# A change to a kernel

A Trainium2 kernel in raw Bass. Each change is traced through the code before it is run; then its result is given, and at the end why.

## The inputs

From the reference program:

~~~python
kernel_name = 'mk_dlrm_tower_d1_rec_r8_b8f143'
~~~

The reference program's inputs, by name, type and shape:

~~~text
dense_ctx: float32 [2048, 16]
ids: int32 [2048, 39]
tbl_0: float32 [1000, 32]
tbl_1: float32 [125000, 32]
tbl_2: float32 [12500, 32]
tbl_3: float32 [12500, 32]
tbl_4: float32 [1000, 32]
tbl_5: float32 [1250, 32]
tbl_6: float32 [1000, 32]
tbl_7: float32 [1000, 32]
tbl_8: float32 [12500, 32]
tbl_9: float32 [1000, 32]
tbl_10: float32 [1000, 32]
tbl_11: float32 [1000, 32]
tbl_12: float32 [1250, 32]
tbl_13: float32 [125000, 32]
tbl_14: float32 [1000, 32]
tbl_15: float32 [1000, 32]
tbl_16: float32 [125000, 32]
tbl_17: float32 [1250, 32]
tbl_18: float32 [125000, 32]
tbl_19: float32 [1250, 32]
tbl_20: float32 [1250, 32]
tbl_21: float32 [125000, 32]
tbl_22: float32 [125000, 32]
tbl_23: float32 [12500, 32]
tbl_24: float32 [1000, 32]
tbl_25: float32 [12500, 32]
tbl_26: float32 [1000, 32]
tbl_27: float32 [125000, 32]
tbl_28: float32 [1250, 32]
tbl_29: float32 [1000, 32]
tbl_30: float32 [1000, 32]
tbl_31: float32 [1000, 32]
tbl_32: float32 [1250, 32]
tbl_33: float32 [1000, 32]
tbl_34: float32 [1250, 32]
tbl_35: float32 [1250, 32]
tbl_36: float32 [1250, 32]
tbl_37: float32 [1000, 32]
tbl_38: float32 [12500, 32]
W_top1: float32 [757, 512]
b_top1: float32 [512]
W_top2: float32 [512, 256]
b_top2: float32 [256]
W_top3: float32 [256, 1]
L0_rec_w: float32 [32, 741, 32]
~~~

## The kernel

This version passes the check below.

~~~python
import numpy as np
import concourse.bass as bass
from concourse import mybir
from contextlib import ExitStack
P = 128
F = 39
D = 32
B = 2048
NB = 512
NT = B // NB
TPG = NB // P
C = P // D
NG = -(-F // C)
DENSE = 16
H1, H2 = 512, 256
PAIRS = F * (F - 1) // 2
HG, HOT = 7, 3
HP, HK = 125, 8
def fields_in(g):
    return min(C, F - C * g)
HOT_SLICES = {1: (0, (8, 10, 8, 8)), 2: (1, (8, 8, 8)), 7: (0, (10, 8, 8, 8)), 8: (0, (10, 8, 10, 10))}
HOT_CHUNKS = sorted(HOT_SLICES)
def gathered(g):
    return HOT_SLICES[g][0] if g in HOT_SLICES else fields_in(g)
def slices_of(g):
    return max(HOT_SLICES[g][1])
def slice_fields(g, k):
    return [x for x, n in enumerate(HOT_SLICES[g][1]) if n > k]
HOT_COLS = {}
HOT_ROWS = {}
HOT_FIELD_COLS = 0
HOT_TABLE_ROWS = 0
for g in HOT_CHUNKS:
    HOT_COLS[g] = HOT_FIELD_COLS
    HOT_FIELD_COLS += TPG * len(HOT_SLICES[g][1])
    for x, n in enumerate(HOT_SLICES[g][1]):
        HOT_ROWS[g, x] = HOT_TABLE_ROWS
        HOT_TABLE_ROWS += n
SLICES_PER_TILE = sum(slices_of(g) for g in HOT_CHUNKS)
UNITS = [(j // C, gi, j) for j in range(F) for gi in range(j // C + 1) if C * gi < j]
NU = len(UNITS)
FIRST = [min(u for u in range(NU) if UNITS[u][0] == g) for g in range(NG)] + [NU]
UPS = 2
NS = NU // UPS
UPB = 4
NBAT = NU // UPB
SPB = UPB // UPS
UPT = P // C
NZ = -(-(PAIRS + DENSE) // P)
def place_sums():
    free = [(t, v % 4, C * (v // 4)) for t in range(NZ) for v in range(UPT)
            if not (t == NZ - 1 and v % 4 == 0 and C * (v // 4) < DENSE)]
    places, rest = [], []
    for g, gi, j in UNITS:
        n = min(C, j - C * gi)
        rest = [r for r in rest if not free or r[0][0] == free[0][0]]
        fits = sorted((r for r in rest if r[1] >= n), key=lambda r: r[1]) if n < C else []
        if fits:
            (tile, quad, row), room = fits[0]
            rest.remove(fits[0])
        else:
            (tile, quad, row), room = free.pop(0), C
        places.append((tile, quad, row))
        if room > n:
            rest.append(((tile, quad, row + n), room - n))
    return places
PLACES = place_sums()
SELW = 2 * D - 1
ER = 4
PW = 8
NPW = NU // PW
WR = 6
ES = 3
OS = 3
PR = 4
XE = 4
TURNS = ((4, 0, 2), (5, 0, 7), (6, 0, 13), (7, 0, 15), (8, 0, 22), (9, 0, 33), (0, 1, 34), (1, 1, 35), (2, 1, 40), (3, 1, 47))
SLICES_PER_BATCH = 2
STACKS = ((4, 0, 4), (5, 0, 9), (6, 0, 14), (7, 0, 21), (8, 0, 28), (9, 0, 36), (0, 1, 37), (1, 1, 44))
STACKS_EARLY = ((2, 0, 0), (3, 0, 1))
PREPS = {-1: (0, 1), 0: (2,), 3: (3,), 11: (4,), 19: (5,), 27: (6,)}
PREP_UNITS = [(0, 8)] + [(8 + 32 * k, 40 + 32 * k) for k in range(6)]
SPLIT_LAG = 1
MLP_BATCHES = [b for b in range(3, NBAT) if not (15 <= b < 20 or 22 <= b < 27 or 35 <= b < 44)]
MLP_BATCHES_LAST = [b for b in range(3, 40) if not (15 <= b < 20 or 22 <= b < 27)]
FIRST_ORDER = (0, 1, 2, 3)
def process_order():
    order = [(0, g) for g in FIRST_ORDER]
    for t in range(NT):
        order += [(t + nxt, g) for g, nxt, b in TURNS if t + nxt < NT]
    return order
ORDER = process_order()
POS = {c: n for n, c in enumerate(ORDER)}
GATHERED = [c for c in ORDER if gathered(c[1])]
GPOS = {c: n for n, c in enumerate(GATHERED)}
LOOKED = [c for c in ORDER if c[1] in HOT_SLICES]
LPOS = {c: n for n, c in enumerate(LOOKED)}
LOOK_BEFORE = {c: sum(slices_of(x[1]) for x in LOOKED[:n]) for n, c in enumerate(LOOKED)}
def rows_count(c):
    n = GPOS[c]
    return sum(16 * TPG * gathered(GATHERED[x][1]) for x in range(n % ER, n + 1, ER))
TAKES = {}
for g, nxt, b in TURNS:
    if g in HOT_SLICES:
        for k in range(slices_of(g)):
            TAKES.setdefault(b + k // SLICES_PER_BATCH, []).append((g, nxt, k))
MLP = ([(1, m, k) for m in range(H1 // P) for k in range(NZ)]
       + [(2, m, k) for m in range(H2 // P) for k in range(H1 // P)]
       + [(3, 0, k) for k in range(H2 // P)])
LAYER_INPUTS = {1: NZ, 2: H1 // P, 3: H2 // P}
ITEM = {(1, m): m for m in range(H1 // P)} | {(2, m): H1 // P + m for m in range(H2 // P)} | {(3, 0): H1 // P + H2 // P}
NI = len(ITEM)
def mlp_pieces(batch, last):
    batches = MLP_BATCHES_LAST if last else MLP_BATCHES
    if batch not in batches:
        return []
    x = batches.index(batch)
    n = len(batches)
    return MLP[len(MLP) * x // n:len(MLP) * (x + 1) // n]
def ends_tile(tile):
    return max(u for u in range(NU) if PLACES[u][0] == tile)
OPENS = {u for u in range(NU) if PLACES[u][:2] not in [p[:2] for p in PLACES[:u]]}
CLOSES = {u for u in range(NU) if PLACES[u][:2] not in [p[:2] for p in PLACES[u + 1:]]}
OPENS_TILE = {u for u in OPENS if PLACES[u][0] not in [p[0] for p in PLACES[:u]]}
EARLY = {b: [(m, k) for m in range(2) for k in range(NZ - 1) if b == 40 + 5 * m + k] for b in range(40, NBAT)}
def tower(nc, tables, ids, hot_ids, hot_rows, dense, w, w1, b1, w2, b2, w3, sel_in, ident_in, y):
    F32, F32R, I32 = mybir.dt.float32, mybir.dt.float32r, mybir.dt.int32
    F16, BF16 = mybir.dt.float16, mybir.dt.bfloat16
    ALU, ACT = mybir.AluOpType, mybir.ActivationFunctionType
    with ExitStack() as ctx:
        def sb(name, shape, dt=F32):
            return ctx.enter_context(nc.sbuf_tensor(name, shape, dt))
        def sem(name):
            return ctx.enter_context(nc.semaphore(name))
        w4 = sb("w4", [P, WR, PW * P], F32R)
        eT = sb("eT", [P, NG + XE, NB])
        e_rows = sb("e_rows", [P, ER, TPG, P])
        parts = sb("parts", [P, 2, 2, NB], F32R)
        e4 = sb("e4", [P, ES, C, NB], F32R)
        prod = sb("prod", [P, PR, UPS, NB])
        zT = sb("zT", [P, 2, NZ, NB])
        h1 = sb("h1", [P, H1 // P, NB])
        w1s = sb("w1s", [P, NZ, H1])
        w2s = sb("w2s", [P, H1 // P, H2])
        w3s = sb("w3s", [P, H2 // P])
        b1s = sb("b1s", [P, H1 // P])
        b2s = sb("b2s", [P, H2 // P])
        tb = sb("tb", [P, 3, HOT_TABLE_ROWS * D], BF16)
        hot_idx = sb("hot_idx", [P, 2, C * NB], F16)
        one_hot = sb("one_hot", [P, OS, C * NB], BF16)
        idx = sb("idx", [P, NT, F * TPG], I32)
        ids16 = sb("ids16", [P, 2, P], F16)
        sel = sb("sel", [P, SELW])
        ident = sb("ident", [P, P])
        dense_g = sb("dense_g", [P, NT, TPG, DENSE])
        row8 = sb("row8", [P, HK])
        row10 = sb("row10", [P, 10])
        h2 = zT[:, :, NZ - H2 // P:NZ, :]
        y_sb = h1[0:1, 0, :]
        zroom = zT[:, 1, :, :].rearrange("p k n -> p (k n)")
        hroom = h1[:, :, :].rearrange("p m n -> p (m n)")
        w_in_room = hroom[:, 0:2 * NB]
        w_hi_room = hroom[:, 2 * NB:4 * NB].bitcast(F32R)
        ids_f = prod[:, 0, :, :].rearrange("p u n -> p (u n)")[:, 0:NT * HOT_FIELD_COLS]
        def table_room(g):
            first, rows = HOT_ROWS[g, 0], sum(HOT_SLICES[g][1])
            if g == HOT_CHUNKS[-1]:
                first = 0
            return zroom[0:HP, first * D:(first + rows) * D]
        def table_part(g, part):
            first, rows = HOT_ROWS[g, 0], sum(HOT_SLICES[g][1])
            return tb[0:HP, part, first * D:(first + rows) * D]
        scratch = nc.dram_tensor("scratch", (NT, NG, C, 2, D, NB), F32, kind="Internal").ap()
        w_parts = nc.dram_tensor("w_parts", (2, D, NU * P), F32, kind="Internal").ap()
        hot16 = nc.dram_tensor("hot16", (NT * HOT_FIELD_COLS, P), F16, kind="Internal").ap()
        u_ps = ctx.enter_context(nc.psum_tensor("u_ps", [P, 2, UPS, NB], F32))
        z_ps = ctx.enter_context(nc.psum_tensor("z_ps", [P, 2, NB], F32))
        t_ps = ctx.enter_context(nc.psum_tensor("t_ps", [P, NB], F32))
        m_ps = ctx.enter_context(nc.psum_tensor("m_ps", [P, NB], F32))
        end_ps = [m_ps[:, :], t_ps[:, :], u_ps[:, 0, 0, :], u_ps[:, 0, 1, :],
                  u_ps[:, 1, 0, :], u_ps[:, 1, 1, :], z_ps[:, 0, :]]
        s_idx = sem("s_idx")
        s_ident = sem("s_ident")
        s_row8 = sem("s_row8")
        s_sel = sem("s_sel")
        s_dense = sem("s_dense")
        s_mlpw = sem("s_mlpw")
        s_idf = sem("s_idf")
        s_idt = sem("s_idt")
        s_id16 = sem("s_id16")
        s_hot16 = sem("s_hot16")
        s_row = sem("s_row")
        s_table = [sem(f"s_table{g}") for g in HOT_CHUNKS]
        s_thi = sem("s_thi")
        s_tres = sem("s_tres")
        s_tmid = sem("s_tmid")
        s_tlo = sem("s_tlo")
        s_wraw = sem("s_wraw")
        s_whi = sem("s_whi")
        s_wlo = sem("s_wlo")
        s_wout = sem("s_wout")
        s_w4 = [sem(f"s_w4{r}") for r in range(WR)]
        s_rows = [sem(f"s_rows{r}") for r in range(ER)]
        s_tp = sem("s_tp")
        s_eh = sem("s_eh")
        s_et = sem("s_et")
        s_el = sem("s_el")
        s_scr = [sem(f"s_scr{r}") for r in range(2)]
        s_e4 = [sem(f"s_e4{r}") for r in range(ES)]
        s_pad = sem("s_pad")
        s_hidx = [sem(f"s_hidx{r}") for r in range(2)]
        s_hot = sem("s_hot")
        s_look = sem("s_look")
        s_u = sem("s_u")
        s_mul = sem("s_mul")
        s_red = sem("s_red")
        s_zc = sem("s_zc")
        s_m = sem("s_m")
        s_mc = sem("s_mc")
        s_y = sem("s_y")
        def chunk_no(t, g):
            return NG * t + g
        def e_slot(t, g):
            return NG + g if t % 2 and g < XE else g
        def step_after(t, g):
            return NS * t + -(-FIRST[g + 1] // UPS)
        block = ctx.enter_context(nc.Block())
        @block.gpsimd
        def _(pool):
            pool.wait_ge(s_idx, 16)
            for c in GATHERED:
                t, g = c
                r = GPOS[c] % ER
                if GPOS[c] >= ER:
                    pool.wait_ge(s_tp, GPOS[c] - ER + 1)
                for q in range(gathered(g)):
                    f = C * g + q
                    for n in range(TPG):
                        pool.indirect_dma_start(
                            e_rows[:, r, n, D * q:D * q + D], None, tables[f],
                            bass.IndirectOffsetOnAxis(ap=idx[:, t, f * TPG + n:f * TPG + n + 1], axis=0),
                        ).then_inc(s_rows[r], 16)
        @block.sync
        def _(sp):
            def load_weights(k):
                a, b = PREP_UNITS[k]
                n = (b - a) * D
                if k > 0:
                    sp.wait_ge(s_wout, 32 * k)
                sp.dma_start(w_in_room[:, 0:n], w[:, a * P:b * P].rearrange("a (s n) -> a s n", s=C)).then_inc(s_wraw, 16)
            def store_weights(k):
                a, b = PREP_UNITS[k]
                n = (b - a) * D
                sp.wait_ge(s_whi, k + 1)
                sp.dma_start(w_parts[0][:, a * P:b * P].rearrange("a (s n) -> a s n", s=C),
                             w_hi_room[:, 0:n].bitcast(F32)).then_inc(s_wout, 16)
                sp.wait_ge(s_wlo, k + 1)
                sp.dma_start(w_parts[1][:, a * P:b * P].rearrange("a (s n) -> a s n", s=C),
                             w_in_room[:, 0:n]).then_inc(s_wout, 16)
            def bring_piece(t, p):
                n = NPW * t + p
                if n >= NPW * NT:
                    return
                if t == 0:
                    prep = [k for k, (a, b) in enumerate(PREP_UNITS) if a <= PW * p < b][0]
                    sp.wait_ge(s_wout, 32 * (prep + 1))
                if n >= WR:
                    sp.wait_ge(s_u, (n - WR + 1) * PW // UPS)
                for r in range(4):
                    sp.dma_start(w4[D * r:D * r + D, n % WR, :].bitcast(F32),
                                 w_parts[r // 2][:, PW * P * p:PW * P * (p + 1)]).then_inc(s_w4[n % WR], 16)
            def load_table(g):
                if g == HOT_CHUNKS[-1]:
                    sp.wait_ge(s_tlo, 2)
                room = table_room(g)
                for x, n in enumerate(HOT_SLICES[g][1]):
                    at = HOT_ROWS[g, x] - HOT_ROWS[g, 0]
                    sp.dma_start(room[:, at * D:(at + n) * D], tables[C * g + HOT_SLICES[g][0] + x].rearrange("(p k) c -> p (k c)", k=n)
                                 ).then_inc(s_table[HOT_CHUNKS.index(g)], 16)
            def load_hot_indices(c):
                t, g = c
                n = LPOS[c]
                if n >= 2:
                    before = LOOKED[n - 2]
                    sp.wait_ge(s_hot, LOOK_BEFORE[before] + slices_of(before[1]))
                cols = len(HOT_SLICES[g][1]) * TPG
                first = t * HOT_FIELD_COLS + HOT_COLS[g]
                src = hot16[first:first + cols, :].rearrange("(o c) p -> o (c p)", o=1).broadcast_to([HP, cols * P])
                sp.dma_start(hot_idx[0:HP, n % 2, 0:cols * P], src).then_inc(s_hidx[n % 2], 16)
            def store_parts(c):
                t, g = c
                n = POS[c]
                rows = D * fields_in(g)
                here = scratch[t, g, 0:fields_in(g)]
                sp.wait_ge(s_eh, n + 1)
                sp.dma_start(here[:, 0], parts[0:rows, n % 2, 0, :].bitcast(F32)).then_inc(s_scr[n % 2], 16)
                sp.wait_ge(s_el, n + 1)
                sp.dma_start(here[:, 1], parts[0:rows, n % 2, 1, :].bitcast(F32)).then_inc(s_scr[n % 2], 16)
            def stack_chunk(c):
                t, g = c
                n = chunk_no(t, g)
                nj = fields_in(g)
                if n >= ES:
                    sp.wait_ge(s_u, step_after((n - ES) // NG, (n - ES) % NG))
                sp.wait_ge(s_scr[POS[c] % 2], 32 * (POS[c] // 2 + 1))
                for r in range(2):
                    sp.dma_start(e4[2 * D * r:2 * D * (r + 1), n % ES, 0:nj, :].bitcast(F32),
                                 scratch[t, g, 0:nj].rearrange("j h a n -> (h a) j n")).then_inc(s_e4[n % ES], 16)
            sp.dma_start(idx[:, :, :], ids.rearrange("t p n -> p t n")).then_inc(s_idx, 16)
            sp.dma_start(ident[:, :], ident_in).then_inc(s_ident, 16)
            load_table(1)
            load_weights(0)
            sp.dma_start(row8[:, :], hot_rows).then_inc(s_row8, 16)
            load_table(2)
            sp.dma_start(sel[:, :], sel_in).then_inc(s_sel, 16)
            sp.wait_ge(s_id16, 1)
            for half in range(2):
                rows = NT * HOT_FIELD_COLS // 2
                sp.dma_start(hot16[half * rows:(half + 1) * rows, :], ids16[0:rows, half, :]).then_inc(s_hot16, 16)
            sp.wait_ge(s_hot16, 32)
            load_hot_indices((0, 1))
            load_hot_indices((0, 2))
            load_table(7)
            store_weights(0)
            load_weights(1)
            bring_piece(0, 0)
            sp.dma_start(dense_g[:, :, :, :], dense.rearrange("t p n d -> p t (n d)").rearrange("p t (n d) -> p t n d", d=DENSE)).then_inc(s_dense, 16)
            store_parts((0, 0))
            stack_chunk((0, 0))
            store_weights(1)
            load_weights(2)
            for p in range(1, 5):
                bring_piece(0, p)
            load_table(8)
            for g in (1, 2):
                store_parts((0, g))
                stack_chunk((0, g))
            store_parts((0, 3))
            for dst, src in ((w1s[:, :, :], w1), (w2s[:, :, :], w2), (w3s[:, :], w3), (b1s[:, :], b1), (b2s[:, :], b2)):
                sp.dma_start(dst, src).then_inc(s_mlpw, 16)
            for t in range(NT):
                for b in range(NBAT):
                    if t == 0 and b in PREPS:
                        for k in PREPS[b]:
                            store_weights(k)
                            if k + 1 < len(PREP_UNITS):
                                load_weights(k + 1)
                    for g, nxt, at in TURNS:
                        done = at + (slices_of(g) - 1) // SLICES_PER_BATCH if g in HOT_SLICES else at
                        if done == b - 1 and t + nxt < NT:
                            store_parts((t + nxt, g))
                    for g, nxt, at in (STACKS_EARLY if t else ((3, 0, 1),)):
                        if at == b:
                            stack_chunk((t + nxt, g))
                    for g, nxt, at in STACKS:
                        if at == b and t + nxt < NT:
                            stack_chunk((t + nxt, g))
                    if b * UPB % PW == 0:
                        p = b * UPB // PW + WR - 1
                        bring_piece(t + p // NPW, p % NPW)
                    for c in LOOKED[2:]:
                        at = [(x, at) for x, nxt, at in TURNS if x == c[1] and c[0] - nxt == t]
                        if at and at[0][1] - 3 == b:
                            load_hot_indices(c)
        @block.tensor
        def _(pe):
            def transpose_ids():
                pe.wait_ge(s_idf, 1)
                pe.wait_ge(s_ident, 16)
                rows = NT * HOT_FIELD_COLS // 2
                for half in range(2):
                    last = nc.tensor.transpose(m_ps[0:rows, half * P:half * P + P], ids_f[:, half * rows:(half + 1) * rows], ident[:, :])
                last.then_inc(s_idt, 1)
            def turn(c):
                pe.wait_ge(s_rows[GPOS[c] % ER], rows_count(c))
                if POS[c] > 0:
                    pe.wait_ge(s_et, POS[c])
                n = D * gathered(c[1])
                for b in range(TPG):
                    last = nc.tensor.transpose(t_ps[0:n, b * P:b * P + P], e_rows[:, GPOS[c] % ER, b, 0:n], ident[:, :])
                last.then_inc(s_tp, 1)
            def look_up(c, k):
                t, g = c
                if k == 0 and POS[c] > 0:
                    pe.wait_ge(s_et, POS[c])
                if k == 0 and t == 0:
                    pe.wait_ge(s_tlo, HOT_CHUNKS.index(g) + 1)
                n = LOOK_BEFORE[c] + k
                pe.wait_ge(s_hot, n + 1)
                q0, sizes = HOT_SLICES[g]
                for part in range(3):
                    for here, x in enumerate(slice_fields(g, k)):
                        col = (HOT_ROWS[g, x] + k) * D
                        last = nc.tensor.matmul(t_ps[D * (q0 + x):D * (q0 + x + 1), :], tb[0:HP, part, col:col + D],
                                                one_hot[0:HP, n % OS, here * NB:(here + 1) * NB],
                                                start=k == 0 and part == 0, stop=k == sizes[x] - 1 and part == 2,
                                                skip_group_check=True)
                last.then_inc(s_look, 1)
            def interact(t, n):
                s = NS * t + n
                if s >= 2:
                    pe.wait_ge(s_mul, s - 1)
                slots = [e_slot(t, UNITS[UPS * n + i][1]) for i in range(UPS)]
                for i in range(UPS):
                    u = UPS * n + i
                    g, gi, j = UNITS[u]
                    if u in FIRST:
                        c = chunk_no(t, g)
                        pe.wait_ge(s_e4[c % ES], 32 * (c // ES + 1))
                    if u % PW == 0:
                        p = NPW * t + u // PW
                        pe.wait_ge(s_w4[p % WR], 64 * (p // WR + 1))
                    place = i if slots[0] <= slots[1] else 1 - i
                    p = NPW * t + u // PW
                    last = nc.tensor.matmul(u_ps[:, s % 2, place, :], w4[:, p % WR, (u % PW) * P:(u % PW + 1) * P],
                                            e4[:, chunk_no(t, g) % ES, j - C * g, :], start=True, stop=True)
                last.then_inc(s_u, 1)
            def add_dense(t):
                bank = (NZ * t + NZ - 1) % 2
                pe.wait_ge(s_dense, 16)
                for b in range(TPG):
                    nc.tensor.matmul(z_ps[0:DENSE, bank, b * P:b * P + P], dense_g[:, t, b, :],
                                     ident[:, :], start=False, stop=False, skip_group_check=True)
            def reduce(t, batch):
                pe.wait_ge(s_mul, NS * t + SPB * (batch + 1))
                if batch == NBAT - 1:
                    add_dense(t)
                for n in range(SPB * batch, SPB * (batch + 1)):
                    slots = [e_slot(t, UNITS[UPS * n + i][1]) for i in range(UPS)]
                    for i in range(UPS):
                        u = UPS * n + i
                        tile, quad, row = PLACES[u]
                        z = NZ * t + tile
                        if u in OPENS_TILE and z >= 2:
                            pe.wait_ge(s_zc, z - 1)
                        place = i if slots[0] <= slots[1] else 1 - i
                        last = nc.tensor.matmul(z_ps[D * quad:D * quad + D, z % 2, :],
                                                sel[:, D - 1 - row:2 * D - 1 - row], prod[:, (NS * t + n) % PR, place, :],
                                                start=u in OPENS, stop=u in CLOSES, skip_group_check=True)
                    last.then_inc(s_red, 1)
            def mlp_piece(t, layer, m, k):
                if (layer, m, k) == (1, 0, 0):
                    pe.wait_ge(s_mlpw, 16 * 5)
                    pe.wait_ge(s_zc, NZ * (t + 1))
                elif k == 0:
                    pe.wait_ge(s_mc, NI * t + ITEM[layer, m])
                stop = k == LAYER_INPUTS[layer] - 1
                if layer == 1:
                    last = nc.tensor.matmul(m_ps[:, :], w1s[:, k, m * P:m * P + P], zT[:, t % 2, k, :], start=k == 0, stop=stop)
                elif layer == 2:
                    last = nc.tensor.matmul(m_ps[:, :], w2s[:, k, m * P:m * P + P], h1[:, k, :], start=k == 0, stop=stop)
                else:
                    last = nc.tensor.matmul(m_ps[0:1, :], w3s[:, k:k + 1], h2[:, t % 2, k, :], start=k == 0, stop=stop)
                if stop:
                    last.then_inc(s_m, 1)
            def early_piece(t, m, k):
                if (m, k) == (0, 0):
                    pe.wait_ge(s_mc, NI * t)
                if (m, k) == (1, 0):
                    pe.wait_ge(s_et, len(ORDER))
                pe.wait_ge(s_zc, NZ * t + k + 1)
                nc.tensor.matmul(end_ps[m], w1s[:, k, m * P:m * P + P], zT[:, t % 2, k, :], start=k == 0, stop=False)
            def finish(t):
                pe.wait_ge(s_mul, NS * (t + 1))
                for m in (2, 3):
                    for k in range(NZ - 1):
                        if k == NZ - 2:
                            pe.wait_ge(s_zc, NZ * t + NZ - 1)
                        nc.tensor.matmul(end_ps[m], w1s[:, k, m * P:m * P + P], zT[:, t % 2, k, :], start=k == 0, stop=False)
                reduce(t, NBAT - 1)
                pe.wait_ge(s_zc, NZ * (t + 1))
                for m in range(H1 // P):
                    nc.tensor.matmul(end_ps[m], w1s[:, NZ - 1, m * P:m * P + P], zT[:, t % 2, NZ - 1, :],
                                     start=False, stop=True).then_inc(s_m, 1)
                for k in range(H1 // P):
                    pe.wait_ge(s_mc, NI * t + k + 1)
                    for m in range(H2 // P):
                        last = nc.tensor.matmul(end_ps[ITEM[2, m]], w2s[:, k, m * P:m * P + P], h1[:, k, :],
                                                start=k == 0, stop=k == H1 // P - 1)
                        if k == H1 // P - 1:
                            last.then_inc(s_m, 1)
                for k in range(H2 // P):
                    pe.wait_ge(s_mc, NI * t + ITEM[2, k] + 1)
                    last = nc.tensor.matmul(end_ps[ITEM[3, 0]][0:1, :], w3s[:, k:k + 1], h2[:, t % 2, k, :],
                                            start=k == 0, stop=k == H2 // P - 1)
                last.then_inc(s_m, 1)
            transpose_ids()
            pe.wait_ge(s_sel, 16)
            for g in FIRST_ORDER:
                if gathered(g):
                    turn((0, g))
                if g in HOT_SLICES:
                    for k in range(slices_of(g)):
                        look_up((0, g), k)
            for t in range(NT):
                for b in range(NBAT):
                    pieces = mlp_pieces(b, t == NT - 1) if t else []
                    for x in range(SPB):
                        interact(t, SPB * b + x)
                        for piece in pieces[len(pieces) * x // SPB:len(pieces) * (x + 1) // SPB]:
                            mlp_piece(t - 1, *piece)
                    if b:
                        reduce(t, b - 1)
                    elif t:
                        reduce(t - 1, NBAT - 1)
                    for g, nxt, at in TURNS:
                        if at == b and gathered(g) and t + nxt < NT:
                            turn((t + nxt, g))
                    for g, nxt, k in TAKES.get(b, ()):
                        if t + nxt < NT:
                            look_up((t + nxt, g), k)
                    if t == NT - 1:
                        for m, k in EARLY.get(b, ()):
                            early_piece(t, m, k)
            finish(NT - 1)
        @block.scalar
        def _(act):
            def take_chunk(c):
                t, g = c
                n = POS[c]
                rows = D * fields_in(g)
                if n >= 2:
                    act.wait_ge(s_scr[n % 2], 32 * (n // 2))
                if g in HOT_SLICES:
                    act.wait_ge(s_look, LOOK_BEFORE[c] + slices_of(g))
                else:
                    act.wait_ge(s_tp, GPOS[c] + 1)
                nc.scalar.copy(parts[0:rows, n % 2, 0, :], t_ps[0:rows, :]).then_inc(s_eh, 1)
                before = t - 2 if g < XE else t - 1
                if before >= 0:
                    act.wait_ge(s_mul, NS * (before + 1))
                nc.scalar.copy(eT[0:rows, e_slot(t, g), :], t_ps[0:rows, :]).then_inc(s_et, 1)
            def weights_high(k):
                a, b = PREP_UNITS[k]
                n = (b - a) * D
                act.wait_ge(s_wraw, 16 * (k + 1))
                nc.scalar.copy(w_hi_room[:, 0:n], w_in_room[:, 0:n]).then_inc(s_whi, 1)
            def table_high(g):
                n = HOT_CHUNKS.index(g)
                act.wait_ge(s_table[n], 16 * len(HOT_SLICES[g][1]))
                nc.scalar.copy(table_part(g, 0), table_room(g)).then_inc(s_thi, 1)
            def table_middle(g):
                act.wait_ge(s_tres, HOT_CHUNKS.index(g) + 1)
                nc.scalar.copy(table_part(g, 1), table_room(g)).then_inc(s_tmid, 1)
            def take_z(t, tile):
                z = NZ * t + tile
                act.wait_ge(s_red, NS * t + ends_tile(tile) // UPS + 1)
                nc.scalar.copy(zT[:, t % 2, tile, :], z_ps[:, z % 2, :]).then_inc(s_zc, 1)
            def take_mlp(t, layer, m, src):
                act.wait_ge(s_m, NI * t + ITEM[layer, m] + 1)
                if layer == 1:
                    if m == 0 and t > 0:
                        act.wait_ge(s_y, 16 * t)
                    nc.scalar.activation(h1[:, m, :], src, ACT.Relu, bias=b1s[:, m:m + 1]).then_inc(s_mc, 1)
                elif layer == 2:
                    nc.scalar.activation(h2[:, t % 2, m, :], src, ACT.Relu, bias=b2s[:, m:m + 1]).then_inc(s_mc, 1)
                else:
                    nc.scalar.copy(y_sb, src[0:1, :]).then_inc(s_mc, 1)
                    act.wait_ge(s_mc, NI * (t + 1))
                    act.dma_start(y[t:t + 1, :], y_sb).then_inc(s_y, 16)
            act.wait_ge(s_idx, 16)
            f = ids_f.rearrange("p (t n) -> p t n", t=NT)
            for g in HOT_CHUNKS:
                first = (C * g + HOT_SLICES[g][0]) * TPG
                n = len(HOT_SLICES[g][1]) * TPG
                last = nc.scalar.copy(f[:, :, HOT_COLS[g]:HOT_COLS[g] + n], idx[:, :, first:first + n])
            last.then_inc(s_idf, 1)
            table_high(1)
            act.wait_ge(s_idt, 1)
            rows = NT * HOT_FIELD_COLS // 2
            nc.scalar.copy(ids16[0:rows, :, :].rearrange("r h p -> r (h p)"), m_ps[0:rows, 0:2 * P]).then_inc(s_id16, 1)
            weights_high(0)
            table_middle(1)
            table_high(2)
            table_middle(2)
            weights_high(1)
            take_chunk((0, 0))
            take_chunk((0, 1))
            table_high(7)
            table_middle(7)
            take_chunk((0, 2))
            table_high(8)
            table_middle(8)
            take_chunk((0, 3))
            for t in range(NT):
                for b in range(NBAT):
                    if t == 0 and b in PREPS:
                        for k in PREPS[b]:
                            weights_high(k)
                    if t:
                        for layer, m, k in mlp_pieces(b, t == NT - 1):
                            if k == LAYER_INPUTS[layer] - 1:
                                take_mlp(t - 1, layer, m, m_ps[:, :])
                    for tile in range(NZ):
                        done = ends_tile(tile) // UPB + 1
                        if done == b:
                            take_z(t, tile)
                        elif t and done == NBAT and b == 0:
                            take_z(t - 1, tile)
                    for g, nxt, at in TURNS:
                        done = at + (slices_of(g) - 1) // SLICES_PER_BATCH if g in HOT_SLICES else at
                        if done == b and t + nxt < NT:
                            take_chunk((t + nxt, g))
            t = NT - 1
            take_z(t, NZ - 1)
            for layer, m in ITEM:
                take_mlp(t, layer, m, end_ps[ITEM[layer, m]])
            act.wait_ge(s_y, 16 * NT)
        @block.vector
        def _(dve):
            def split_chunk(c):
                t, g = c
                n = POS[c]
                rows = D * fields_in(g)
                dve.wait_ge(s_et, n + 1)
                nc.vector.tensor_tensor(parts[0:rows, n % 2, 1, :], eT[0:rows, e_slot(t, g), :],
                                        parts[0:rows, n % 2, 0, :].bitcast(F32), ALU.subtract).then_inc(s_el, 1)
            def weights_low(k):
                a, b = PREP_UNITS[k]
                n = (b - a) * D
                dve.wait_ge(s_whi, k + 1)
                nc.vector.tensor_tensor(w_in_room[:, 0:n].bitcast(F32R), w_in_room[:, 0:n], w_hi_room[:, 0:n].bitcast(F32),
                                        ALU.subtract).then_inc(s_wlo, 1)
            def table_rest(g):
                dve.wait_ge(s_thi, HOT_CHUNKS.index(g) + 1)
                nc.vector.tensor_tensor(table_room(g), table_room(g), table_part(g, 0), ALU.subtract).then_inc(s_tres, 1)
            def table_low(g):
                dve.wait_ge(s_tmid, HOT_CHUNKS.index(g) + 1)
                nc.vector.tensor_tensor(table_part(g, 2), table_room(g), table_part(g, 1), ALU.subtract).then_inc(s_tlo, 1)
            def one_hot_slice(c, k):
                t, g = c
                n = LOOK_BEFORE[c] + k
                if k == 0:
                    dve.wait_ge(s_hidx[LPOS[c] % 2], 16 * (LPOS[c] // 2 + 1))
                if n >= OS:
                    dve.wait_ge(s_look, n - OS + 1)
                fields = slice_fields(g, k)
                for tall in (False, True):
                    here = [(i, x) for i, x in enumerate(fields) if (HOT_SLICES[g][1][x] > HK) == tall]
                    for a, (i, x) in enumerate(here):
                        if a and here[a - 1][1] == x - 1:
                            continue
                        run = 1
                        while a + run < len(here) and here[a + run][1] == x + run:
                            run += 1
                        last = nc.vector.tensor_scalar(one_hot[0:HP, n % OS, i * NB:(i + run) * NB],
                                                       hot_idx[0:HP, LPOS[c] % 2, x * NB:(x + run) * NB],
                                                       (row10 if tall else row8)[0:HP, k:k + 1], None, ALU.is_equal)
                last.then_inc(s_hot, 1)
            def multiply(t, n):
                s = NS * t + n
                dve.wait_ge(s_u, s + 1)
                if s >= PR:
                    dve.wait_ge(s_red, s - PR + 1)
                a, b = sorted(e_slot(t, UNITS[UPS * n + i][1]) for i in range(UPS))
                e = eT[:, a:b + 1:b - a, :] if a != b else eT[:, a:a + 1, :].broadcast_to([P, UPS, NB])
                nc.vector.tensor_tensor(prod[:, s % PR, :, :], u_ps[:, s % 2, :, :], e, ALU.mult).then_inc(s_mul, 1)
            nc.vector.memset(eT[D * fields_in(NG - 1):P, NG - 1, :], 0.0).then_inc(s_pad, 1)
            dve.wait_ge(s_row8, 16)
            for k in range(10):
                nc.vector.tensor_scalar(row10[:, k:k + 1], row8[:, 0:1], 1.25, float(k), ALU.mult, ALU.add).then_inc(s_row, 1)
            table_rest(1)
            weights_low(0)
            table_low(1)
            table_rest(2)
            table_low(2)
            dve.wait_ge(s_pad, 1)
            dve.wait_ge(s_row, 10)
            for k in range(slices_of(1)):
                one_hot_slice((0, 1), k)
            weights_low(1)
            split_chunk((0, 0))
            for k in range(slices_of(2)):
                one_hot_slice((0, 2), k)
            split_chunk((0, 1))
            table_rest(7)
            table_low(7)
            split_chunk((0, 2))
            table_rest(8)
            table_low(8)
            split_chunk((0, 3))
            for t in range(NT):
                for b in range(NBAT):
                    if t == 0 and b in PREPS:
                        for k in PREPS[b]:
                            weights_low(k)
                    takes = [x for x in TAKES.get(b + 1, ()) if t + x[1] < NT]
                    for x in range(SPB):
                        multiply(t, SPB * b + x)
                        for g, nxt, k in takes[len(takes) * x // SPB:len(takes) * (x + 1) // SPB]:
                            one_hot_slice((t + nxt, g), k)
                        if x == 0:
                            for g, nxt, at in TURNS:
                                done = at + (slices_of(g) - 1) // SLICES_PER_BATCH if g in HOT_SLICES else at
                                if done == b - SPLIT_LAG and t + nxt < NT:
                                    split_chunk((t + nxt, g))
def kernel(**inputs):
    import numpy as _np
    import concourse.bacc as _bacc
    from concourse import mybir as _mybir
    from concourse.bass_utils import run_bass_kernel_spmd as _run
    nc = _bacc.Bacc("TRN2", target_bir_lowering=False, num_devices=1)
    arrays = {}
    def give(name, a):
        a = _np.ascontiguousarray(a)
        arrays[f"in_{name}_dram"] = a
        return nc.dram_tensor(f"in_{name}_dram", a.shape, _mybir.dt.from_np(a.dtype), kind="ExternalInput").ap()
    tables = [give(f"tbl_{f}", inputs[f"tbl_{f}"]) for f in range(F)]
    ids = _np.asarray(inputs["ids"])
    ids_in = give("ids", ids.reshape(NT, TPG, P, F).transpose(0, 2, 3, 1).reshape(NT, P, F * TPG))
    hot_fields = slice(C * HG + C - HOT, C * HG + C)
    hot_ids = give("hot_ids", ids[:, hot_fields].reshape(NT, NB, HOT).transpose(0, 2, 1))
    hot_rows = give("hot_rows", (_np.arange(P)[:, None] * HK + _np.arange(HK)).astype(_np.float32))
    dense = _np.asarray(inputs["dense_ctx"]).reshape(NT, TPG, P, DENSE).transpose(0, 2, 1, 3)
    dense_in = give("dense", dense)
    w = _np.asarray(inputs["L0_rec_w"])
    w1 = _np.asarray(inputs["W_top1"])
    w_units = _np.zeros((D, NU, C, D), w.dtype)
    w1_rows = _np.zeros((NZ * P, H1), w1.dtype)
    for u, (g, gi, j) in enumerate(UNITS):
        tile, quad, row = PLACES[u]
        for q in range(min(C, j - C * gi)):
            i = C * gi + q
            pair = i * F - i * (i + 1) // 2 + j - i - 1
            w_units[:, u, q, :] = w[:, pair, :]
            w1_rows[tile * P + D * quad + row + q] = w1[pair]
    w1_rows[(NZ - 1) * P:(NZ - 1) * P + DENSE] = w1[PAIRS:]
    w_in = give("w", w_units.reshape(D, NU * P))
    w1_in = give("w1", w1_rows.reshape(NZ, P, H1).transpose(1, 0, 2))
    w2_in = give("w2", _np.asarray(inputs["W_top2"]).reshape(H1 // P, P, H2).transpose(1, 0, 2))
    w3_in = give("w3", _np.asarray(inputs["W_top3"]).reshape(H2 // P, P).T)
    b1_in = give("b1", _np.asarray(inputs["b_top1"]).reshape(H1 // P, P).T)
    b2_in = give("b2", _np.asarray(inputs["b_top2"]).reshape(H2 // P, P).T)
    sel = _np.zeros((P, SELW), _np.float32)
    for p in range(P):
        sel[p, D - 1 + p // D] = 1.0
    sel_in = give("sel", sel)
    ident_in = give("ident", _np.eye(P, dtype=_np.float32))
    y = nc.dram_tensor("out_y_dram", (NT, NB), _mybir.dt.float32, kind="ExternalOutput").ap()
    tower(nc, tables, ids_in, hot_ids, hot_rows, dense_in, w_in, w1_in, b1_in, w2_in, b2_in, w3_in, sel_in, ident_in, y)
    r = _run(nc, [arrays], core_ids=[0])
    return r.results[0]["out_y_dram"].reshape(B, 1)
~~~

## The check

Each version is built for the chip and then run in the instruction-level simulator with its race detector on. The run must end, and the outputs must be finite and agree with the reference within bounds. A version can fail by a data race, a semaphore race, a deadlock, NaN or inf, wrong values, a read of memory that it has not written, or a refusal by the build. The simulator fills memory that was never written with NaN and refuses most reads of bytes that still belong to an earlier tile. The race detector takes semaphore waits and drains, with what follows from them, as order. Queue order serves between TensorE's matmuls and transposes, except in the row-tile case below; on another engine it does not order a compute instruction's write after an earlier compute instruction's read, whatever the distance. It also counts as data races, when nothing orders them, two engines on one PSUM bank and 32-partition quadrant, reads included; two matmuls from different row tiles of one tiling mode into one bank and quadrant; and two Pool instructions in which different Q7 cores both read or both write the same 16 partitions, the cores being counted from each operand's start partition. A wait on an engine's compute instruction covers its earlier compute instructions. Most reads of SBUF or PSUM bytes last written under another tensor's name are refused, padding included.

## Change 1, to the kernel above

~~~diff
--- before.py
+++ after.py
@@ -74,49 +74,65 @@
 OS = 3
 PR = 4
 XE = 4
-TURNS = ((4, 0, 2), (5, 0, 7), (6, 0, 13), (7, 0, 15), (8, 0, 22), (9, 0, 33), (0, 1, 34), (1, 1, 35), (2, 1, 40), (3, 1, 47))
-SLICES_PER_BATCH = 2
-STACKS = ((4, 0, 4), (5, 0, 9), (6, 0, 14), (7, 0, 21), (8, 0, 28), (9, 0, 36), (0, 1, 37), (1, 1, 44))
-STACKS_EARLY = ((2, 0, 0), (3, 0, 1))
-PREPS = {-1: (0, 1), 0: (2,), 3: (3,), 11: (4,), 19: (5,), 27: (6,)}
+PREPS = {0: (2,), 3: (3,), 11: (4,), 19: (5,), 27: (6,)}
 PREP_UNITS = [(0, 8)] + [(8 + 32 * k, 40 + 32 * k) for k in range(6)]
-SPLIT_LAG = 1
-MLP_BATCHES = [b for b in range(3, NBAT) if not (15 <= b < 20 or 22 <= b < 27 or 35 <= b < 44)]
-MLP_BATCHES_LAST = [b for b in range(3, 40) if not (15 <= b < 20 or 22 <= b < 27)]
-FIRST_ORDER = (0, 1, 2, 3)
-def process_order():
-    order = [(0, g) for g in FIRST_ORDER]
-    for t in range(NT):
-        order += [(t + nxt, g) for g, nxt, b in TURNS if t + nxt < NT]
-    return order
-ORDER = process_order()
+BEGIN = ((1, (), range(10)), (0, (0,), ()), (2, (0,), range(8)))
+FIRST_TILE = ((3, 0, 4, ()), (4, 0, 8, ()), (5, 0, 12, ()), (7, 0, None, (13, 13, 14, 14, 15, 15, 16, 16, 17, 17)), (6, 0, 18, ()),
+              (8, 0, None, (20, 20, 21, 21, 22, 22, 23, 23, 24, 24)), (9, 0, 39, ()), (0, 1, 40, ()),
+              (1, 1, None, (41, 41, 42, 42, 43, 43, 44, 44, 45, 45)), (2, 1, 46, (46, 46, 47, 47, 48, 48, 49, 49)))
+OTHER_TILES = ((3, 0, 0, ()), (4, 0, 3, ()), (5, 0, 7, ()), (6, 0, 12, ()),
+               (7, 0, None, (13, 14, 15, 16, 17, 18, 19, 19, 20, 20)), (8, 0, None, (21, 22, 23, 24, 25, 26, 27, 27, 28, 28)),
+               (9, 0, 31, ()), (0, 1, 34, ()), (1, 1, None, (35, 36, 37, 38, 39, 40, 40, 41, 41, 42)),
+               (2, 1, 43, (43, 44, 45, 46, 47, 48, 49, 49)))
+def chunks_of_tile(t):
+    return [x for x in (OTHER_TILES if t else FIRST_TILE) if t + x[1] < NT]
+ORDER = [(0, g) for g, turn, slices in BEGIN] + [(t + nxt, g) for t in range(NT) for g, nxt, turn, slices in chunks_of_tile(t)]
 POS = {c: n for n, c in enumerate(ORDER)}
 GATHERED = [c for c in ORDER if gathered(c[1])]
 GPOS = {c: n for n, c in enumerate(GATHERED)}
 LOOKED = [c for c in ORDER if c[1] in HOT_SLICES]
 LPOS = {c: n for n, c in enumerate(LOOKED)}
 LOOK_BEFORE = {c: sum(slices_of(x[1]) for x in LOOKED[:n]) for n, c in enumerate(LOOKED)}
+assert len(ORDER) == NT * NG == len(POS)
 def rows_count(c):
     n = GPOS[c]
     return sum(16 * TPG * gathered(GATHERED[x][1]) for x in range(n % ER, n + 1, ER))
-TAKES = {}
-for g, nxt, b in TURNS:
-    if g in HOT_SLICES:
-        for k in range(slices_of(g)):
-            TAKES.setdefault(b + k // SLICES_PER_BATCH, []).append((g, nxt, k))
+TURNS, TAKES, COMPLETE, INDICES, STACKS = {}, {}, {}, {}, {}
+for t in range(NT):
+    for g, nxt, turn, slices in chunks_of_tile(t):
+        c = (t + nxt, g)
+        if turn is not None:
+            TURNS.setdefault(NBAT * t + turn, []).append(c)
+        for k, b in enumerate(slices):
+            TAKES.setdefault(NBAT * t + b, []).append((c, k))
+        COMPLETE.setdefault(NBAT * t + max(slices or (turn,)), []).append(c)
+        if slices:
+            INDICES.setdefault(NBAT * t + slices[0] - 4, []).append(c)
+for b, cs in COMPLETE.items():
+    for c in cs:
+        n = NG * c[0] + c[1] - ES
+        free = NBAT * (n // NG) + (FIRST[n % NG + 1] - 1) // UPB + 1
+        STACKS.setdefault(max(b + 2, free), []).append(c)
 MLP = ([(1, m, k) for m in range(H1 // P) for k in range(NZ)]
        + [(2, m, k) for m in range(H2 // P) for k in range(H1 // P)]
        + [(3, 0, k) for k in range(H2 // P)])
 LAYER_INPUTS = {1: NZ, 2: H1 // P, 3: H2 // P}
 ITEM = {(1, m): m for m in range(H1 // P)} | {(2, m): H1 // P + m for m in range(H2 // P)} | {(3, 0): H1 // P + H2 // P}
 NI = len(ITEM)
+def spread_mlp(last):
+    work = {}
+    for b in range(3, 39 if last else 48):
+        slices = sum(list(x[3]).count(b) for x in OTHER_TILES if not (last and x[1]))
+        work[b] = 3 * slices + (2 if any(x[2] == b for x in OTHER_TILES) else 0)
+    taken = []
+    for n in range(len(MLP)):
+        b = min(work, key=lambda b: (work[b], b))
+        work[b] += 4
+        taken.append(b)
+    return sorted(taken)
+MLP_AT = {last: spread_mlp(last) for last in (False, True)}
 def mlp_pieces(batch, last):
-    batches = MLP_BATCHES_LAST if last else MLP_BATCHES
-    if batch not in batches:
-        return []
-    x = batches.index(batch)
-    n = len(batches)
-    return MLP[len(MLP) * x // n:len(MLP) * (x + 1) // n]
+    return [piece for piece, b in zip(MLP, MLP_AT[last]) if b == batch]
 def ends_tile(tile):
     return max(u for u in range(NU) if PLACES[u][0] == tile)
 OPENS = {u for u in range(NU) if PLACES[u][:2] not in [p[:2] for p in PLACES[:u]]}
@@ -155,6 +171,7 @@
         dense_g = sb("dense_g", [P, NT, TPG, DENSE])
         row8 = sb("row8", [P, HK])
         row10 = sb("row10", [P, 10])
+        pause = sb("pause", [P, 512])
         h2 = zT[:, :, NZ - H2 // P:NZ, :]
         y_sb = h1[0:1, 0, :]
         zroom = zT[:, 1, :, :].rearrange("p k n -> p (k n)")
@@ -218,6 +235,7 @@
         s_m = sem("s_m")
         s_mc = sem("s_mc")
         s_y = sem("s_y")
+        s_pause = sem("s_pause")
         def chunk_no(t, g):
             return NG * t + g
         def e_slot(t, g):
@@ -228,6 +246,7 @@
         @block.gpsimd
         def _(pool):
             pool.wait_ge(s_idx, 16)
+            paused = 0
             for c in GATHERED:
                 t, g = c
                 r = GPOS[c] % ER
@@ -240,6 +259,11 @@
                             e_rows[:, r, n, D * q:D * q + D], None, tables[f],
                             bass.IndirectOffsetOnAxis(ap=idx[:, t, f * TPG + n:f * TPG + n + 1], axis=0),
                         ).then_inc(s_rows[r], 16)
+                        if GPOS[c] > 1:
+                            if paused:
+                                pool.wait_ge(s_pause, paused)
+                            nc.gpsimd.memset(pause[:, :], 0.0).then_inc(s_pause, 1)
+                            paused += 1
         @block.sync
         def _(sp):
             def load_weights(k):
@@ -311,31 +335,31 @@
             load_table(1)
             load_weights(0)
             sp.dma_start(row8[:, :], hot_rows).then_inc(s_row8, 16)
-            load_table(2)
-            sp.dma_start(sel[:, :], sel_in).then_inc(s_sel, 16)
             sp.wait_ge(s_id16, 1)
             for half in range(2):
                 rows = NT * HOT_FIELD_COLS // 2
                 sp.dma_start(hot16[half * rows:(half + 1) * rows, :], ids16[0:rows, half, :]).then_inc(s_hot16, 16)
+            load_table(2)
             sp.wait_ge(s_hot16, 32)
             load_hot_indices((0, 1))
             load_hot_indices((0, 2))
+            sp.dma_start(sel[:, :], sel_in).then_inc(s_sel, 16)
             load_table(7)
+            sp.dma_start(dense_g[:, :, :, :], dense.rearrange("t p n d -> p t (n d)").rearrange("p t (n d) -> p t n d", d=DENSE)).then_inc(s_dense, 16)
             store_weights(0)
             load_weights(1)
             bring_piece(0, 0)
-            sp.dma_start(dense_g[:, :, :, :], dense.rearrange("t p n d -> p t (n d)").rearrange("p t (n d) -> p t n d", d=DENSE)).then_inc(s_dense, 16)
+            store_parts((0, 1))
+            stack_chunk((0, 1))
+            store_weights(1)
+            load_weights(2)
             store_parts((0, 0))
             stack_chunk((0, 0))
-            store_weights(1)
-            load_weights(2)
             for p in range(1, 5):
                 bring_piece(0, p)
             load_table(8)
-            for g in (1, 2):
-                store_parts((0, g))
-                stack_chunk((0, g))
-            store_parts((0, 3))
+            store_parts((0, 2))
+            stack_chunk((0, 2))
             for dst, src in ((w1s[:, :, :], w1), (w2s[:, :, :], w2), (w3s[:, :], w3), (b1s[:, :], b1), (b2s[:, :], b2)):
                 sp.dma_start(dst, src).then_inc(s_mlpw, 16)
             for t in range(NT):
@@ -345,23 +369,15 @@
                             store_weights(k)
                             if k + 1 < len(PREP_UNITS):
                                 load_weights(k + 1)
-                    for g, nxt, at in TURNS:
-                        done = at + (slices_of(g) - 1) // SLICES_PER_BATCH if g in HOT_SLICES else at
-                        if done == b - 1 and t + nxt < NT:
-                            store_parts((t + nxt, g))
-                    for g, nxt, at in (STACKS_EARLY if t else ((3, 0, 1),)):
-                        if at == b:
-                            stack_chunk((t + nxt, g))
-                    for g, nxt, at in STACKS:
-                        if at == b and t + nxt < NT:
-                            stack_chunk((t + nxt, g))
+                    for c in COMPLETE.get(NBAT * t + b - 1, ()):
+                        store_parts(c)
+                    for c in STACKS.get(NBAT * t + b, ()):
+                        stack_chunk(c)
                     if b * UPB % PW == 0:
                         p = b * UPB // PW + WR - 1
                         bring_piece(t + p // NPW, p % NPW)
-                    for c in LOOKED[2:]:
-                        at = [(x, at) for x, nxt, at in TURNS if x == c[1] and c[0] - nxt == t]
-                        if at and at[0][1] - 3 == b:
-                            load_hot_indices(c)
+                    for c in INDICES.get(NBAT * t + b, ()):
+                        load_hot_indices(c)
         @block.tensor
         def _(pe):
             def transpose_ids():
@@ -485,30 +501,27 @@
                                             start=k == 0, stop=k == H2 // P - 1)
                 last.then_inc(s_m, 1)
             transpose_ids()
+            for g, turned, slices in BEGIN:
+                if turned:
+                    turn((0, g))
+                for k in slices:
+                    look_up((0, g), k)
             pe.wait_ge(s_sel, 16)
-            for g in FIRST_ORDER:
-                if gathered(g):
-                    turn((0, g))
-                if g in HOT_SLICES:
-                    for k in range(slices_of(g)):
-                        look_up((0, g), k)
             for t in range(NT):
                 for b in range(NBAT):
-                    pieces = mlp_pieces(b, t == NT - 1) if t else []
                     for x in range(SPB):
                         interact(t, SPB * b + x)
-                        for piece in pieces[len(pieces) * x // SPB:len(pieces) * (x + 1) // SPB]:
+                    if t:
+                        for piece in mlp_pieces(b, t == NT - 1):
                             mlp_piece(t - 1, *piece)
                     if b:
                         reduce(t, b - 1)
                     elif t:
                         reduce(t - 1, NBAT - 1)
-                    for g, nxt, at in TURNS:
-                        if at == b and gathered(g) and t + nxt < NT:
-                            turn((t + nxt, g))
-                    for g, nxt, k in TAKES.get(b, ()):
-                        if t + nxt < NT:
-                            look_up((t + nxt, g), k)
+                    for c in TURNS.get(NBAT * t + b, ()):
+                        turn(c)
+                    for c, k in TAKES.get(NBAT * t + b, ()):
+                        look_up(c, k)
                     if t == NT - 1:
                         for m, k in EARLY.get(b, ()):
                             early_piece(t, m, k)
@@ -565,23 +578,22 @@
                 n = len(HOT_SLICES[g][1]) * TPG
                 last = nc.scalar.copy(f[:, :, HOT_COLS[g]:HOT_COLS[g] + n], idx[:, :, first:first + n])
             last.then_inc(s_idf, 1)
-            table_high(1)
             act.wait_ge(s_idt, 1)
             rows = NT * HOT_FIELD_COLS // 2
             nc.scalar.copy(ids16[0:rows, :, :].rearrange("r h p -> r (h p)"), m_ps[0:rows, 0:2 * P]).then_inc(s_id16, 1)
+            table_high(1)
+            table_middle(1)
             weights_high(0)
-            table_middle(1)
             table_high(2)
             table_middle(2)
+            take_chunk((0, 1))
             weights_high(1)
             take_chunk((0, 0))
-            take_chunk((0, 1))
             table_high(7)
             table_middle(7)
             take_chunk((0, 2))
             table_high(8)
             table_middle(8)
-            take_chunk((0, 3))
             for t in range(NT):
                 for b in range(NBAT):
                     if t == 0 and b in PREPS:
@@ -597,10 +609,8 @@
                             take_z(t, tile)
                         elif t and done == NBAT and b == 0:
                             take_z(t - 1, tile)
-                    for g, nxt, at in TURNS:
-                        done = at + (slices_of(g) - 1) // SLICES_PER_BATCH if g in HOT_SLICES else at
-                        if done == b and t + nxt < NT:
-                            take_chunk((t + nxt, g))
+                    for c in COMPLETE.get(NBAT * t + b, ()):
+                        take_chunk(c)
             t = NT - 1
             take_z(t, NZ - 1)
             for layer, m in ITEM:
@@ -660,40 +670,37 @@
             for k in range(10):
                 nc.vector.tensor_scalar(row10[:, k:k + 1], row8[:, 0:1], 1.25, float(k), ALU.mult, ALU.add).then_inc(s_row, 1)
             table_rest(1)
-            weights_low(0)
             table_low(1)
-            table_rest(2)
-            table_low(2)
             dve.wait_ge(s_pad, 1)
             dve.wait_ge(s_row, 10)
             for k in range(slices_of(1)):
                 one_hot_slice((0, 1), k)
+            weights_low(0)
+            table_rest(2)
+            table_low(2)
+            split_chunk((0, 1))
             weights_low(1)
+            for k in range(OS):
+                one_hot_slice((0, 2), k)
             split_chunk((0, 0))
-            for k in range(slices_of(2)):
+            for k in range(OS, slices_of(2)):
                 one_hot_slice((0, 2), k)
-            split_chunk((0, 1))
             table_rest(7)
             table_low(7)
             split_chunk((0, 2))
             table_rest(8)
             table_low(8)
-            split_chunk((0, 3))
             for t in range(NT):
                 for b in range(NBAT):
                     if t == 0 and b in PREPS:
                         for k in PREPS[b]:
                             weights_low(k)
-                    takes = [x for x in TAKES.get(b + 1, ()) if t + x[1] < NT]
                     for x in range(SPB):
                         multiply(t, SPB * b + x)
-                        for g, nxt, k in takes[len(takes) * x // SPB:len(takes) * (x + 1) // SPB]:
-                            one_hot_slice((t + nxt, g), k)
-                        if x == 0:
-                            for g, nxt, at in TURNS:
-                                done = at + (slices_of(g) - 1) // SLICES_PER_BATCH if g in HOT_SLICES else at
-                                if done == b - SPLIT_LAG and t + nxt < NT:
-                                    split_chunk((t + nxt, g))
+                    for c in COMPLETE.get(NBAT * t + b - 1, ()):
+                        split_chunk(c)
+                    for c, k in TAKES.get(NBAT * t + b + 1, ()):
+                        one_hot_slice(c, k)
 def kernel(**inputs):
     import numpy as _np
     import concourse.bacc as _bacc
~~~

### Trace

**Step 1. Hunks in order.**
- Constants: `TURNS`, `FIRST_ORDER` and `PREPS[-1]` give way to `BEGIN`, `FIRST_TILE` and `OTHER_TILES`, from which `ORDER`, `TAKES`, `COMPLETE`, `INDICES` and `STACKS` are made. `spread_mlp` places the MLP pieces.
- SBUF: `pause` [P, 512]; a semaphore `s_pause`.
- Pool: after each gather from `GPOS` 2 on, a memset of `pause`.
- Sync: the prologue is reordered; `store_parts((0, 3))` leaves it; loop lookups use the new tables.
- Tensor: the prologue follows `BEGIN`; MLP pieces come after both steps of a batch.
- Scalar: the prologue is reordered; `take_chunk((0, 3))` leaves it.
- Vector: the prologue is reordered; `split_chunk((0, 3))` leaves it; in the loop, `split_chunk` and `one_hot_slice` come after both multiplies.

**Step 2. Space.** Bytes per partition, each large tensor: `w4` 24576, `eT` 28672, `e_rows` 8192, `parts` 8192, `e4` 24576, `prod` 16384, `zT` 24576 (NZ = 6), `h1` 8192, `w1s` 12288, `w2s` 4096. These make 159744. `tb` has 130 rows: 3·130·64 = 24960. `hot_idx` 8192, `one_hot` 12288, `idx` 2496, `ids16` 512, `sel` 252, `ident` 512, `dense_g` 1024, small ones 104. The old total is 210084; with `pause` it is 212132. The Trainium skill's SBUF page gives about 208 KiB usable, so about 700 bytes remain. Rounding of the few small tensors to 32 bytes costs about 92. It fits on these numbers.

**Step 3. The tables.** `ORDER` has 3 from `BEGIN`, 10 each from tiles 0, 1 and 2, and 7 from tile 3: 40 = NT·NG, so the assert holds. `POS` starts (0,1)=0, (0,0)=1, (0,2)=2, (0,3)=3. 

**Step 4. Pool memsets.** Does one memset overwrite the previous without order? `pool.wait_ge(s_pause, paused)` precedes each but the first, and `paused` equals the increments issued so far. Nothing reads `pause`, and it carries no data onward.

**Step 5. Prologue.** Does the new order block itself?
- Chunk (0,1): `look_up` needs `s_tlo` 1 and one-hot slices. Vector runs `table_rest(1)`, `table_low(1)`, then ten slices; slice n waits `s_look >= n - 2`, supplied by earlier look-ups on TensorE.
- ScalarE's `table_middle(1)` precedes `weights_high(0)`, so `table_low(1)` is fed.
- `take_chunk((0, 1))` waits `s_look` 10. `weights_high(1)` then waits `s_wraw` 32, from `load_weights(1)`, which waits `s_wout` 32; that needs `weights_low(0)`, placed before `split_chunk((0, 1))`.
- `one_hot_slice((0, 2), k)` for k = 0..2 waits `s_look` 8..10, all from (0,1). Then `split_chunk((0, 0))` waits `s_et` 2, given by `take_chunk((0, 0))`, after `turn((0, 0))`. Slice k = 3 waits `s_look` 11, from the first look-up of (0,2), which waits `s_et` 2. It proceeds.
- `take_chunk((0, 2))`, n = 2, waits `s_scr[0] >= 32`, from `store_parts((0, 1))`, issued earlier on Sync.
The prologue runs through.

**Step 6. When chunk 3 is first needed.** Units per field j are ceil(j/4): j = 1..3 give 3 units, j = 4 one, j = 5..7 six, so 10 before j = 8. j = 8 gives 2, j = 9..11 give 9, so 21 before j = 12. Hence `FIRST` begins 0, 3, 10, 21. Unit 21 is in step 10 (units 20 and 21) and batch 5 (steps 10 and 11).

In `interact(0, 10)`, `u in FIRST` is true for 21: `pe.wait_ge(s_e4[c % ES], 32 * (c // ES + 1))` with c = 3 is `s_e4[0] >= 64`. Chunk 0 gives 32. The other 32 come only from `stack_chunk((0, 3))` (chunk 6 is later and itself follows on Sync).

**Step 7. When chunk 3 is made.** `(3, 0, 4, ())` puts `turn` at batch 4 and `COMPLETE[4] = [(0, 3)]`.
- TensorE: `turn((0, 3))` comes at the end of batch 4, before step 10. Fine.
- ScalarE: `take_chunk((0, 3))` at b = 4; its `s_scr[1] >= 32` is met by the store of (0,0). Then `s_eh` and `s_et` reach 4.
- Sync: `store_parts` at b = 5, where `sp.wait_ge(s_el, n + 1)` asks for 4. `STACKS` for (0,3): free = 2//4 + 1 = 1, so max(6, 1) = 6.

Is stacking at Sync's b = 6 already too late? Sync is not tied to TensorE's batch number as such; its `s_u` waits are those of `bring_piece` and of `stack_chunk`, which for (0,3) asks only for `s_u >= 2`. At b = 4, p = 7 waits `s_u >= 8`; at b = 6, p = 8 waits `s_u >= 12`, but the stack line precedes that call. So Sync's place alone does not block.

**Step 8. Who gives `s_el` = 4.** Only `split_chunk((0, 3))` on Vector. The prologue splits (0,1), (0,0) and (0,2), giving 3. In the loop the line is `for c in COMPLETE.get(NBAT * t + b - 1, ()): split_chunk(c)`, so key 4 is taken at b = 5. It stands after
`for x in range(SPB): multiply(t, SPB * b + x)`
which at b = 5 runs `multiply(0, 10)` and `multiply(0, 11)`.

`multiply(0, 10)` begins `dve.wait_ge(s_u, s + 1)`, thus `s_u >= 11`. That eleventh increment is attached to the last matmul of step 10, behind the wait of step 6.

The circle: step 10 on TensorE waits `s_e4[0]` 64; Sync's stack waits `s_scr[1] >= 64`, whose low-part store waits `s_el` 4; the split on Vector stands behind `multiply(0, 10)`, which waits step 10. Vector's queue is in order, so the split cannot overtake. In the former code the split of (0,3) was done in the prologue, so no such circle existed.

**Step 9. Could anything open the circle?** Could `s_u` reach 11 otherwise? Each `interact` increments once, and step 10 is the eleventh. Could `s_e4[0]` reach 64? Only chunks divisible by 3 add to it, two DMAs of 16 each; chunk 6 is turned at 18. No line opens it.

**Step 10. Remaining places.** Other tiles turn (t,3) at batch 0, split at 1 and need it at 5. In tile 0, chunk 4 turns at 8, splits behind the multiplies of batch 9 and is needed at unit 36, step 18, batch 9: the same circle again, were the first removed. Chunk 5 completes at 12 and is needed at unit 55, step 27, batch 13, again the same. The MLP lists keep order, and the last tile's pieces end before batch 39, ahead of `EARLY` at 40.

**Step 11. Weighing.** The stop at step 10 of tile 0 depends on no timing. No earlier race was found in the prologue, and space fits with a thin margin. The forecast is a hang: TensorE, Sync and Vector wait on each other in batch 5 of the first tile.

Verdict before the run: it deadlocks (chance of passing: 3 in 100).

### Result

The version deadlocked.

~~~text
DeadlockException: Deadlock detected!
simulate(): machine quiescent with 31 timeline(s) still parked — deadlock:
  core 0 I-2081: parked on SemWait { wait: SyncWait { sync_type: semaphore, id: 136, ant_name: Some("s_el"), wait_mode: sem_ge_imm, wait_value: Some(4), wait_reg: None }, receive_overhead_ns: 0 }
  core 0 I-3172: parked on SemWait { wait: SyncWait { sync_type: semaphore, id: 139, ant_name: Some("s_e40"), wait_mode: sem_ge_imm, wait_value: Some(64), wait_reg: None }, receive_overhead_ns: 29 }
  core 0 I-497: parked on SemWait { wait: SyncWait { sync_type: semaphore, id: 133, ant_name: Some("s_tp"), wait_mode: sem_ge_imm, wait_value: Some(4), wait_reg: None }, receive_overhead_ns: 8 }
  core 0 I-7412: parked on SemWait { wait: SyncWait { sync_type: semaphore, id: 133, ant_name: Some("s_tp"), wait_mode: sem_ge_imm, wait_value: Some(4), wait_reg: None }, receive_overhead_ns: 8 }
[cut]
~~~

## Trying a fix

Step 8 found the circle: `s_el` 4 is `store_parts((0, 3))` on Sync, `s_e40` 64 is step 10 on TensorE. The `s_tp` 4 waits lie downstream; the message is cut. The splits must precede the multiplies, which also cures chunks 4 and 5 of step 10.

~~~diff
--- before.py
+++ after.py
@@ -696,8 +696,8 @@
                         for k in PREPS[b]:
                             weights_low(k)
+                    for c in COMPLETE.get(NBAT * t + b - 1, ()):
+                        split_chunk(c)
                     for x in range(SPB):
                         multiply(t, SPB * b + x)
-                    for c in COMPLETE.get(NBAT * t + b - 1, ()):
-                        split_chunk(c)
                     for c, k in TAKES.get(NBAT * t + b + 1, ()):
                         one_hot_slice(c, k)
~~~

The split at the head of batch b waits only for the take of batch b - 1, which needs multiplies and one-hot slices already issued. Chunks 3, 4, 5 and 6 of tile 0 are then split before the multiplies of batches 5, 9, 13 and 19, where TensorE first needs them. Space and counts stay unchanged. The new risk is a Vector wait on ScalarE before a batch; no circle through it appears. A later fault hidden by the stop remains possible. Chance of passing: 88 in 100.

The patched version passed the check.

The run confirms that the deadlock is gone; the patched version was not run on a chip. The patch cures the fault. It gives up Vector's multiplies running ahead of a split in every batch that has one, though first need coincides only in batches 5, 9, 13 and 19 of tile 0. So "must precede the multiplies" is too strong: earlier turns in `FIRST_TILE` that put each of these splits in a batch before the chunk's first need would break the circle too. For chunk 6 an earlier batch number alone would not do: its turn waits for the take of chunk 7, whose look-ups run through batch 17, so it would also have to move ahead of chunk 7, or those look-ups would have to move earlier.

## Why change 1 failed

A wait in an in-order queue holds everything behind it, so what produces an item must not stand behind a wait for a step that consumes that same item. The rule comes from the code's waits and from VectorE's queue, which the Trainium skill's TensorE page has strictly first in, first out; a chip would hang too; not run. Before the change, the prologue split chunk 3, and `TURNS` completed the later chunks several batches before their first need.

The trace in hindsight. Steps 6 to 8 decided it, and they hold. Step 10 is right about chunks 4 and 5 but leaves out chunk 6: `FIRST[6]` is 78, step 39, batch 19, and the chunk was turned at 18 and split in batch 19. The patched version puts that split, too, ahead of the multiplies, as the forecast of the try counted. It still carries `pause`, so its pass settles the space sum of step 2 as far as the build goes.

To carry over. When a schedule table moves a producing chain later, count for each chunk the batch of first need and the batch in which every engine's link runs; a link placed behind a wait that only the step of first need, or a later one, can satisfy closes a cycle.
